# A change to a kernel

A Trainium2 kernel in raw Bass. Each change is traced through the code before it is run; then its result is given, and at the end why.

## The inputs

The reference program's inputs, by name, type and shape:

~~~text
x: float32 [6250, 256]
src: int32 [100000]
dst: int32 [100000]
edge_attr_256: float32 [100000, 256]
edge_attr_64: float32 [100000, 64]
edge_weight: float32 [100000]
L0_gnn_W: float32 [256, 256]
L0_gnn_att_src: float32 [4, 64]
L0_gnn_att_dst: float32 [4, 64]
L0_gnn_bias: float32 [256]
L0_gnn_prelu_a: float32 [1]
L1_gnn_W1: float32 [256, 256]
L1_gnn_b1: float32 [256]
L1_gnn_W2: float32 [256, 256]
L1_gnn_b2: float32 [256]
L1_gnn_gamma: float32 [256]
L1_gnn_beta: float32 [256]
L2_gnn_W: float32 [256, 256]
L2_gnn_b: float32 [256]
L3_gnn_Wq: float32 [256, 256]
L3_gnn_bq: float32 [256]
L3_gnn_Wk: float32 [256, 256]
L3_gnn_bk: float32 [256]
L3_gnn_Wv: float32 [256, 256]
L3_gnn_bv: float32 [256]
L3_gnn_We: float32 [64, 32]
L3_gnn_be: float32 [32]
L3_gnn_Wo: float32 [256, 256]
L3_gnn_bo: float32 [256]
L3_gnn_ln1_g: float32 [256]
L3_gnn_ln1_b: float32 [256]
L3_gnn_ln2_g: float32 [256]
L3_gnn_ln2_b: float32 [256]
L3_gnn_W1: float32 [256, 1024]
L3_gnn_b1: float32 [1024]
L3_gnn_W2: float32 [1024, 256]
L3_gnn_b2: float32 [256]
L3_gnn_alpha: float32 [1]
L3_gnn_beta: float32 [1]
~~~

## The kernel

This version passes the check below. Parts that the changes do not touch are left out, as marked.

~~~python
import numpy as np
from contextlib import ExitStack, contextmanager
import concourse.bass as bass
from concourse import mybir
F32 = mybir.dt.float32
I32 = mybir.dt.int32
BF16 = mybir.dt.bfloat16
ALU = mybir.AluOpType
ACT = mybir.ActivationFunctionType
AX = mybir.AxisListType
P = 128
N = 6250
E = 100000
D = 256
NODE_TILES = -(-N // P)
# ... lines 16 to 18 left out
SPARE_ROW = NODE_TILES * P
GROUP = 4
RING = 4
STEPS = -(-(EDGE_TILES + NODE_TILES - 1) // (GROUP * RING)) * GROUP * RING
PASSES = STEPS // (GROUP * RING)
SEL_TILES = 7
IDX_ROWS = SEL_TILES * P
EA_TILES = STEPS - (NODE_TILES - 1)
EDGE_D, HEAD_D = 64, 32
# ... lines 28 to 30 left out
HALF = STEPS // 2
# ... lines 32 to 36 left out
    def sem(name):
        held.append(nc.alloc_semaphore(name=name))
        return held[-1]
# ... lines 40 to 43 left out
class Chain:
    def __init__(self, eng, sem, base=0):
        self.eng, self.sem, self.base, self.n = eng, sem, base, 0
    def tick(self, ins):
        ins.then_inc(self.sem, 1)
        self.n += 1
        return ins
    def wait(self):
        self.eng.wait_ge(self.sem, self.base + self.n)
    def then(self, ins):
        self.tick(ins)
        self.wait()
def long_loop(eng, start, end):
    return eng.bass.Fori(start, end, engines=bass.OrderedEngineSet([eng.engine]), hint_back_edge=True)
def passes(eng, count):
    yield 0
    with eng.Fori(1, count) as it:
        yield it
# ... lines 62 to 66 left out
def wait_if_any(eng, sem, count):
    if not isinstance(count, int) or count > 0:
        eng.wait_ge(sem, count)
def one_ahead(eng, nc, table, top, ahead, now, depth=1):
    def one_pass(it, last):
        steps = None
        if table is not None:
            steps = load_indices(nc, eng, table, it * (RING * GROUP), RING * GROUP, top)
        for q in range(RING):
            if q + depth < RING:
                ahead(it, q + depth)
            elif not last:
                ahead(it + 1, q + depth - RING)
            now(it, q, steps)
    for q in range(depth):
        ahead(0, q)
    one_pass(0, False)
    with eng.Fori(1, PASSES - 1) as it:
        one_pass(it, False)
    one_pass(PASSES - 1, True)
def load_indices(nc, eng, row, at, count, top):
    _, values = nc.values_load_multi_w_load_instructions(
        row[0:1, bass.ds(at, count)], engines=[eng.engine], min_val=0, max_val=top,
        skip_runtime_bounds_check_because="step tables are built in range by prepare()")
    return values
# ... lines 92 to 95 left out
    def sb(name, shape, dt=F32):
        return ctx.enter_context(nc.sbuf_tensor(name, shape, dt))
    def dram(name, shape, dt=F32):
        return nc.dram_tensor(name, shape, dt, kind="Internal").ap()
    k.lane = sb("lane", [P, 1])
    k.iota = sb("iota", [P, P])
    k.ident = sb("ident", [P, P])
    k.src_idx = sb("src_idx", [P, STEPS], I32)
    k.src = sb("src_f", [P, STEPS])
    k.dloc = sb("dloc", [P, STEPS])
    k.keep = sb("keep", [P, STEPS])
    k.weight = sb("weight", [P, STEPS])
    k.first_gap = sb("first_gap", [P, STEPS], BF16)
    k.last_gap = sb("last_gap", [P, STEPS], BF16)
    k.ones_row = sb("ones_row", [1, P])
    k.step_j = sb("step_j", [1, STEPS], I32)
    k.step_i = sb("step_i", [1, STEPS], I32)
    k.psum = ctx.enter_context(nc.psum_tensor("psum", [P, 8, 512], F32))
# ... lines 114 to 122 left out
    k.edge_rows = dram("edge_rows", (STEPS // GROUP, P, GROUP * HEAD_D))
    k.gcn = [dram(f"gcn{a}", (NP, D)) for a in range(GROUP)]
# ... lines 125 to 132 left out
def staged(stages, unrolled=False):
    def loop(eng):
        def one_pass(it):
            for b in range(PAIRS):
                for lag, run in stages:
                    if b >= lag:
                        if not (isinstance(it, int) and it == NODE_PASSES):
                            run(it, b - lag)
                    elif not (isinstance(it, int) and it == 0):
                        run(it - 1, b - lag + PAIRS)
# ... lines 143 to 152 left out
def transpose_pair(pe, psum_bank, rows, ident, halves=2):
# ... lines 154 to 158 left out
def prepare(nc, k, src, dst, weight, gcn_bias, x, w, att_src, att_dst, bias):
    with ExitStack() as ctx:
        def sb(name, shape, dt=F32):
            return ctx.enter_context(nc.sbuf_tensor(name, shape, dt))
        sem = ctx.enter_context(semaphores(nc))
        raw = sb("p_raw", [P, 2, SEL_TILES, P], I32)
        spare = k.acc[:].rearrange("p t w -> p (t w)")
        tiles = spare[:, 0:SEL_TILES * 3 * P].rearrange("p (c a l) -> p c a l", c=SEL_TILES, a=3)
        spare = spare[:, SEL_TILES * 3 * P:]
# ... lines 168 to 173 left out
        last = sb("p_last", [NODE_TILES, 1])
        left = sb("p_left", [NODE_TILES, STEPS])
        jrow = sb("p_jrow", [P, STEPS])
        irow = sb("p_irow", [P, STEPS])
# ... lines 178 to 180 left out
        spare = spare[:, SEL_TILES * STEPS:]
# ... lines 182 to 202 left out
        rows_stored, tables_stored = sem("p_rows_stored"), sem("p_tables_stored")
# ... lines 204 to 484 left out
def gat_edges(nc, k):
    H = 4
    SB = P // H
    BLOCKS = STEPS // SB
    GB = SB // GROUP
# ... lines 490 to 494 left out
    with ExitStack() as ctx:
        def sb(name, shape, dt=F32):
            return ctx.enter_context(nc.sbuf_tensor(name, shape, dt))
        sem = ctx.enter_context(semaphores(nc))
# ... lines 499 to 501 left out
        spread = [sb(f"e0_spread{b}", [P, GROUP * P], BF16) for b in range(2)]
        onehot = [sb(f"e0_onehot{b}", [P, GROUP, P]) for b in range(2)]
# ... lines 504 to 517 left out
        idx_ready, passed = sem("e0_idx_ready"), sem("e0_passed")
# ... lines 519 to 566 left out
        def _(act):
# ... lines 568 to 576 left out
            for it in ends_apart(act, ROUNDS):
                for u in range(2):
                    n = it * 2 + u
                    start = isinstance(it, int) and it == 0 and u == 0
                    for q in range(GB):
# ... lines 582 to 585 left out
                        if q == 3 and not (isinstance(it, int) and it == ROUNDS - 1):
                            act.wait_ge(gathered[u], (it + 1) * (16 * SB))
                            act.copy(idx[u][:], k.src_idx[:, bass.ds((n + 2) * SB, SB)]).then_inc(idx_ready, 1)
# ... lines 589 to 658 left out
        def _(dve):
            OPS = 13
# ... lines 661 to 663 left out
            setup = Chain(dve, cleared)
# ... lines 665 to 668 left out
            setup.wait()
# ... lines 670 to 681 left out
            def mark(n, q):
                wait_if_any(dve, summed, n * SB + (q - 1) * GROUP + 2 * SB)
                one_hot(dve, k, onehot[q % 2], n * GB + q).then_inc(onehot_ready, 1)
# ... lines 685 to 692 left out
            def rescale(n, j):
                at = k.acc[:, bass.ds(j, 1), :].rearrange("p o w -> p (o w)")
                dve.wait_ge(added, n * NADD + GROUP)
                dve.tensor_tensor(at[:, 0:D].rearrange("p (h c) -> p h c", h=H),
                                  at[:, 0:D].rearrange("p (h c) -> p h c", h=H),
                                  scale[:].unsqueeze(2).to_broadcast([P, H, D // H]), ALU.mult).then_inc(added, 1)
                dve.tensor_tensor(at[:, D:D + H], at[:, D:D + H], scale[:], ALU.mult).then_inc(added, 1)
            def add_group(n, q, js):
                for s in range(GROUP):
                    st = q * GROUP + s
                    dve.wait_ge(summed, n * SB + st + 1 + 2 * SB)
                    dve.wait_ge(added, n * NADD + 2 + st + GROUP)
# ... lines 705 to 786 left out
            last = BLOCKS - 1
# ... lines 788 to 798 left out
def one_hot(dve, k, out, g):
    return dve.tensor_tensor(out[:], k.iota[:].unsqueeze(1).to_broadcast([P, GROUP, P]),
                             k.dloc[:, bass.ds(g * GROUP, GROUP)].unsqueeze(2).to_broadcast([P, GROUP, P]),
                             ALU.is_equal)
def flat(t):
    return t.rearrange("p t d -> p (t d)")
def over_tiles(row, width=D):
    return row.unsqueeze(1).to_broadcast([P, 2, width])
def norm_stats(dve, ch, value, stats, mean_var, var_ready):
    for t in range(2):
        ch.tick(dve.bn_stats(stats[:, t, :], value[:, t, :]))
    ch.wait()
# ... lines 811 to 813 left out
        ins = dve.bn_aggr(mean_var[:, t, :], stats[:, t, :])
    ins.then_inc(var_ready, 1)
def norm_apply(dve, ch, out, value, mean_var, std):
# ... lines 817 to 820 left out
    ch.wait()
def norm_scale(dve, ch, mean_var, std, shift):
    ch.then(dve.reciprocal(std[:], std[:]))
    ch.then(dve.scalar_tensor_tensor(out=shift[:], in0=mean_var[:, :, 0], scalar=-1.0, in1=std[:],
                                     op0=ALU.mult, op1=ALU.mult))
def norm_rows(act, out, value, std, shift):
    for t in range(2):
        ins = act.activation(out[:, t, :], value[:, t, :], ACT.Identity, bias=shift[:, t:t + 1], scale=std[:, t:t + 1])
    return ins
def gat_finish(nc, k, x, slope):
    H = 4
    with ExitStack() as ctx:
        def sb(name, shape, dt=F32):
            return ctx.enter_context(nc.sbuf_tensor(name, shape, dt))
        sem = ctx.enter_context(semaphores(nc))
# ... lines 836 to 840 left out
        B = range(PAIRS)
# ... lines 842 to 848 left out
        shift = [sb(f"n1_shift{b}", [P, 2]) for b in B]
        consts, diff_ready, exps_ready, coef_ready, chain = (
            sem(f"n1_{n}") for n in ("consts", "diff_ready", "exps_ready", "coef_ready", "chain"))
# ... lines 852 to 871 left out
        def _(pool):
            for m in range(NT // 2):
                pool.wait_ge(out_ready, m + 1 + CREDIT)
                pool.dma_start(pair(k.x1, m), k.acc[:, 2 * m:2 * m + 2, 0:D]).then_inc(stored, 16)
# ... lines 876 to 904 left out
        def _(dve):
# ... lines 906 to 938 left out
            def combine(it, b):
# ... lines 940 to 943 left out
                ch.wait()
# ... lines 945 to 960 left out
def gin_edges(nc, k, src_cols, edge_attr):
# ... lines 962 to 968 left out
    with ExitStack() as ctx:
        def sb(name, shape, dt=F32):
            return ctx.enter_context(nc.sbuf_tensor(name, shape, dt))
        sem = ctx.enter_context(semaphores(nc))
# ... lines 973 to 976 left out
        onehot = [sb(f"g_onehot{b}", [P, GROUP, P]) for b in range(2)]
        turns = sb("g_turns", [1, STEPS])
        slot_at, part_at, base_at = (sb(f"g_{n}", [1, STEPS], I32) for n in ("slot_at", "part_at", "base_at"))
# ... lines 980 to 982 left out
        src_landed, slots_ready, slot_chain, idx_ready, passed, moved, added, msg_ready = (
            sem(f"g_{n}") for n in ("src_landed", "slots_ready", "slot_chain", "idx_ready", "passed", "moved", "added",
# ... lines 985 to 1019 left out
        def _(pool):
            def gather(t, n):
# ... lines 1022 to 1025 left out
                pool.sem_inc(passed, 1)
# ... lines 1027 to 1035 left out
        def _(act):
            act.sem_inc(msg_ready, RING)
            act.wait_ge(src_landed, 16)
            act.copy(idx[:], tile_src[:, 0:BATCHES * BATCH * GROUP]).then_inc(idx_ready, BATCHES)
# ... lines 1040 to 1068 left out
        def _(dve):
# ... lines 1070 to 1085 left out
            dve.tensor_scalar(odd, odd, float(GROUP), None, ALU.add).then_inc(slots_ready, 1)
            def mark(at):
                dve.wait_ge(summed, at.g + 1)
                one_hot(dve, k, onehot[at.q % 2], at.g).then_inc(onehot_ready, 1)
# ... lines 1090 to 1094 left out
            def sum_group(at, j):
                dve.wait_ge(summed, at.g + 1 + 2)
                dve.wait_ge(stepped, at.g + 2)
                to = k.acc[:, bass.ds(j, GROUP), :]
# ... lines 1099 to 1114 left out
        def _(pe):
            pe.sem_inc(summed, 2)
            pe.wait_ge(slots_ready, 2)
            for r, h in walk(pe):
                for q in range(ROUND):
# ... lines 1120 to 1122 left out
                    if q % 2 == 0:
                        m = load_indices(nc, pe, slot_at, at.g * GROUP, 2 * GROUP, RING_TILES - 1)
                        to = load_indices(nc, pe, part_at, at.g * GROUP, 2 * GROUP, 2 * GROUP - 1)
# ... lines 1126 to 1132 left out
                    for s in range(GROUP):
                        st = q % 2 * GROUP + s
# ... lines 1135 to 1145 left out
def gin_nodes(nc, k, w1, b1, w2, b2, gamma, beta, w_next):
    with ExitStack() as ctx:
        def sb(name, shape, dt=F32):
            return ctx.enter_context(nc.sbuf_tensor(name, shape, dt))
        sem = ctx.enter_context(semaphores(nc))
        B = range(PAIRS)
# ... lines 1152 to 1162 left out
        shift = [sb(f"n2_shift{b}", [P, 2]) for b in B]
# ... lines 1164 to 1166 left out
        (z_turned, z_copied, mixed, hidden_ready, h_done, h_taken, inner_var, inner_std, var_ready,
         std_ready, scale_ready, out_ready, out_turned, out_copied, next_done, support_ready) = (sem(f"n2_{n}") for n in (
             "z_turned", "z_copied", "mixed", "hidden_ready", "h_done", "h_taken", "inner_var",
# ... lines 1170 to 1172 left out
        setup, outer_chain, inner_chain, norm_chain = (
            sem(f"n2_{n}") for n in ("setup", "outer_chain", "inner_chain", "norm_chain"))
# ... lines 1175 to 1177 left out
        def _(sp):
# ... lines 1179 to 1183 left out
            for it in passes(sp, NODE_PASSES):
# ... lines 1185 to 1189 left out
        def _(pool):
# ... lines 1191 to 1194 left out
            def store(it, b):
                m = it * PAIRS + b
                pool.wait_ge(out_ready, m + 1 + PAIRS)
                pool.dma_start(pair(k.gcn[0], m), out[b][:]).then_inc(stored[b], 16)
# ... lines 1199 to 1202 left out
        def _(act):
# ... lines 1204 to 1208 left out
            def copy_z(it, b):
                act.wait_ge(z_turned, it * PAIRS + b + 1)
                act.copy(flat(turned_sb[b][:]), k.psum[:, Z_BANK, :]).then_inc(z_copied, 1)
            def hide(it, b):
                act.wait_ge(mixed, it * PAIRS + b + 1)
# ... lines 1214 to 1223 left out
            def copy_out(it, b):
                act.wait_ge(out_turned, it * PAIRS + b + 1)
                act.copy(flat(turned_sb[b][:]), k.psum[:, OUT_BANK, :]).then_inc(out_copied, 1)
            def keep_support(it, b):
                m = it * PAIRS + b
                act.wait_ge(next_done, m + 1)
                act.copy(k.support[:, bass.ds(2 * m, 2), :],
                         k.psum[:, NEXT_BANK + b % BANKS, :].rearrange("p (t d) -> p t d", t=2)
                         ).then_inc(support_ready, 1)
            def norm_out(it, b):
# ... lines 1234 to 1236 left out
                norm_rows(act, out[b], y[b], std[b], shift[b]).then_inc(out_ready, 1)
# ... lines 1238 to 1240 left out
        def _(pe):
# ... lines 1242 to 1248 left out
            def turn_z(it, b):
                m = it * PAIRS + b
                pe.wait_ge(z_copied, m + 1)
                turn_pair(pe, k.psum[:, Z_BANK], k.acc[:, 2 * m:2 * m + 2, 0:D], k.ident[:]).then_inc(z_turned, 1)
            def mix(it, b):
# ... lines 1254 to 1261 left out
                ins.then_inc(mixed, 1)
# ... lines 1263 to 1267 left out
            def turn_out(it, b):
# ... lines 1269 to 1271 left out
                turn_pair(pe, k.psum[:, OUT_BANK], out[b], k.ident[:]).then_inc(out_turned, 1)
# ... lines 1273 to 1277 left out
            staged([(2, project), (5, support), (0, turn_z), (1, mix), (4, turn_out)], unrolled=True)(pe)
        @block.vector
        def _(dve):
            dve.sem_inc(out_ready, PAIRS)
            dve.sem_inc(h_taken, BANKS)
            dve.memset(eps[:], LN_EPS).then_inc(setup, 1)
            dve.wait_ge(setup, 1)
            dve.wait_ge(consts, 16 * 7)
            def residual(it, b):
                m = it * PAIRS + b
                ch = Chain(dve, inner_chain, m * 5)
# ... lines 1289 to 1297 left out
                assert ch.n == 5
            def inner_norm(it, b):
                m = it * PAIRS + b
                ch = Chain(dve, norm_chain, m * 8)
# ... lines 1302 to 1304 left out
                dve.wait_ge(beta_added, m + 1)
                ch.then(dve.tensor_tensor(y[b][:], y[b][:], xin[b][:], ALU.add))
                norm_stats(dve, ch, y[b], stats[b], mean_var[b], var_ready)
                assert ch.n == 8
            def out_scale(it, b):
                m = it * PAIRS + b
                ch = Chain(dve, outer_chain, m * 2)
                dve.wait_ge(std_ready, m + 1)
                norm_scale(dve, ch, mean_var[b], std[b], shift[b])
                dve.sem_inc(scale_ready, 1)
# ... lines 1315 to 1348 stand in the diff
        def _(sp):
            sp.dma_start(we_sb[:], we).then_inc(we_landed, 16)
            def load_feat(g, q):
                wait_if_any(sp, rows_done, g - RING + 1)
                i = load_indices(nc, sp, k.step_i, g * GROUP, GROUP, EA_TILES - 1)
                for s in range(GROUP):
                    sp.dma_start(feat[q][0:EDGE_D, s, :], edge_feat[:, bass.ds(i[s] * P, P)]
                                 ).then_inc(feat_landed[q], 16)
            def store_rows(g, q):
                sp.wait_ge(rows_copied, g + 1 + 2)
                sp.dma_start(k.edge_rows[bass.ds(g, 1)].rearrange("o p n -> p (o n)"), edge_rows[q][:]
                             ).then_inc(rows_stored[q], 16)
            for it in passes(sp, PASSES):
# ... lines 1362 to 1368 stand in the diff
                    if not isinstance(it, int) or q >= BEHIND:
                        store_rows(g - BEHIND, (q - BEHIND) % RING)
            for g in range(PASSES * RING - BEHIND, PASSES * RING):
                store_rows(g, g % RING)
            for q in range(RING):
# ... lines 1374 to 1419 stand in the diff
                pe.wait_ge(built, g + 1 + RING)
                pe.wait_ge(mix_ready, g + 1)
                for s in range(GROUP):
                    ins = pe.matmul(k.psum[:, b, s * P:(s + 1) * P], onehot[b][:, s, :], same[b][:, s, :],
                                    start=True, stop=True)
                ins.then_inc(mixed, 1)
                pe.wait_ge(feat_landed[q], (it + 1) * (16 * GROUP))
                pe.wait_ge(rows_copied, g + 1)
                for s in range(GROUP):
# ... lines 1429 to 1439 stand in the diff
                                    k.support[:, bass.ds(j[q * GROUP + s], 1), :].rearrange("p o d -> p (o d)"),
                                    start=True, stop=True)
                ins.then_inc(spread, 1)
            one_ahead(pe, nc, k.step_j, NODE_TILES - 1, mix_group, spread_group)
        @block.scalar
# ... lines 1445 to 1488 stand in the diff
            return ctx.enter_context(nc.sbuf_tensor(name, shape, dt))
        sem = ctx.enter_context(semaphores(nc))
        B = range(PAIRS)
        ws = [sb(f"n3_w{n}", [P, 2, D]) for n in range(3)]
        eps = sb("n3_eps", [P, 1])
        norm_cols = sb("n3_norm_cols", [P, 2, 2])
        b_qkv = sb("n3_b_qkv", [1, 3 * D])
        b_rows = sb("n3_b_rows", [P, 3, D])
        sums = [sb(f"n3_sums{b}", [P, GROUP, 2, D]) for b in B]
# ... lines 1498 to 1505 left out
        shift = [sb(f"n3_shift{b}", [P, 2]) for b in B]
# ... lines 1507 to 1517 left out
        setup, sum_chain, norm_chain, next_chain, xn_chain = (
            sem(f"n3_{n}") for n in ("setup", "sum_chain", "norm_chain", "next_chain", "xn_chain"))
# ... lines 1520 to 1522 left out
        def _(sp):
# ... lines 1524 to 1528 left out
            def load(m, b):
                for a in range(GROUP):
                    sp.dma_start(sums[b][:, a], pair(k.gcn[a], m)).then_inc(landed[b], 16)
            for b in B:
                load(b, b)
            with sp.Fori(1, NODE_PASSES) as it:
# ... lines 1535 to 1553 left out
        def _(act):
# ... lines 1555 to 1562 left out
            def copy_turned(it, b):
                act.wait_ge(turned, it * PAIRS + b + 1)
                act.copy(flat(turned_sb[b % 3][:]), k.psum[:, b % BANKS, :]).then_inc(copied, 1)
            def norm_out(it, b):
                act.wait_ge(out_scaled, it * PAIRS + b + 1)
                wait_if_any(act, stored[b], it * 16)
                norm_rows(act, out[b], y[b], std[b], shift[b]).then_inc(out_ready, 1)
            def norm_xn(it, b):
                act.wait_ge(xn_scaled, it * PAIRS + b + 1)
                wait_if_any(act, kv_stored[b], it * 16)
                norm_rows(act, xn[b], out[b], std[b], shift[b]).then_inc(xn_ready, 1)
            staged([(1, norm_out), (2, norm_xn), (0, root), (1, next_root), (2, copy_turned)])(act)
        @block.tensor
        def _(pe):
# ... lines 1577 to 1583 left out
            for n in range(3):
                ins = pe.matmul(k.psum[:, QKV_BANK + n, 0:D], k.ones_row[:], b_qkv[:, n * D:(n + 1) * D],
# ... lines 1586 to 1589 left out
            def turn_xn(it, b):
# ... lines 1591 to 1593 left out
                turn_pair(pe, k.psum[:, b % BANKS], xn[b], k.ident[:]).then_inc(turned, 1)
# ... lines 1595 to 1608 left out
        def _(dve):
            dve.sem_inc(kv_ready, BANKS)
            ch = Chain(dve, setup)
# ... lines 1612 to 1616 left out
            ch.wait()
# ... lines 1618 to 1621 left out
            ch.wait()
# ... lines 1623 to 1625 left out
            def add_sums(it, b):
                m = it * PAIRS + b
                ch = Chain(dve, sum_chain, m * 5)
# ... lines 1629 to 1631 left out
                ch.then(dve.tensor_tensor(flat(y[b]), flat(y[b]), flat(sums[b][:, 1]), ALU.add))
# ... lines 1633 to 1665 left out
def att_edges(nc, k):
    H = 8
    DH = D // H
    SB = P // H
    BLOCKS = STEPS // SB
    GB = SB // GROUP
# ... lines 1672 to 1679 left out
    WEIGH, SUM, ADD = 6, 7, 8
# ... lines 1681 to 1684 left out
    with ExitStack() as ctx:
        def sb(name, shape, dt=F32):
            return ctx.enter_context(nc.sbuf_tensor(name, shape, dt))
        sem = ctx.enter_context(semaphores(nc))
# ... lines 1689 to 1691 left out
        edge_rows = [sb(f"s3_edge_rows{q}", [P, GROUP * DH]) for q in range(GB)]
        spread = [sb(f"s3_spread{b}", [P, GROUP * P]) for b in range(2)]
        apart = sb("s3_apart", [P, GROUP, P], BF16)
        onehot = [sb(f"s3_onehot{b}", [P, GROUP, P]) for b in range(2)]
        one, minus_lane = sb("s3_one", [P, 1]), sb("s3_minus_lane", [P, 1])
# ... lines 1697 to 1704 left out
        limit = sb("s3_limit", [2, 1])
# ... lines 1706 to 1740 left out
        class Group:
            def __init__(self, n, q, by=0):
                q += by
                self.q = q % GB
                shift = q // GB
# ... lines 1746 to 1760 left out
        def _(sp):
            sp.wait_ge(cleared, SETUP)
# ... lines 1763 to 1770 left out
            def load_tables(at):
                wait_if_any(sp, back_ready, at.n)
                sp.dma_start(stop[:], k.rows_stop[bass.ds(at.n * SB, SB), :].unsqueeze(0)
                             .to_broadcast([H, SB, P + 1])).then_inc(tables_landed, 16)
                for a in range(2):
                    begin = at.n * SB if a == 0 else (STEPS - SB) - at.n * SB
                    for to, row, lo in ((join, a, 1), (gap, 2 + a, 0)):
                        sp.dma_start(to[a:a + 1, :, lo:lo + SB],
                                     k.rows_link[row:row + 1, bass.ds(begin, SB)].unsqueeze(1)
                                     .to_broadcast([1, H, SB])).then_inc(tables_landed, 16)
# ... lines 1781 to 1792 left out
        def _(pool):
            def gather(at):
# ... lines 1795 to 1797 left out
                pool.sem_inc(passed, 1)
                for s in range(GROUP):
                    st = at.q * GROUP + s
                    pool.indirect_dma_start(rows[at.u][:, st, 0:2 * D], None, k.kv,
                                            bass.IndirectOffsetOnAxis(ap=idx[at.u][:, st:st + 1], axis=0)
                                            ).then_inc(gathered[at.slot], 16)
# ... lines 1804 to 1818 left out
        def _(act):
            act.wait_ge(cleared, SETUP)
            for u in range(2):
                act.copy(idx[u][:], k.src_idx[:, u * SB:(u + 1) * SB]).then_inc(idx_ready, 1)
# ... lines 1823 to 1834 left out
            def move_rows(at):
                act.wait_ge(rows_landed[at.q], (at.n + 1) * 16)
                act.copy(k.psum[:, EP, 0:GROUP * DH], edge_rows[at.q][:]).then_inc(rows_moved, 1)
            def part(at):
# ... lines 1839 to 1864 left out
            def next_index(at):
                wait_if_any(act, reduced, (at.n - 2) * GB)
                act.copy(idx[at.u][:], k.src_idx[:, bass.ds(at.n * SB, SB)]).then_inc(idx_ready, 1)
# ... lines 1868 to 1892 left out
        def _(pe):
            pe.wait_ge(cleared, SETUP)
# ... lines 1895 to 1915 left out
            def turn(at):
                pe.wait_ge(logit_ready, at.n + 1)
                pe.transpose(link[:, 0:P], logit[at.u][:].rearrange("p h s -> p (h s)"), k.ident[:]).then_inc(turned, 1)
# ... lines 1919 to 1937 left out
            for n in periods(pe):
                for q in range(GB):
                    done = block_before(n, 1)
# ... lines 1941 to 1951 left out
        def _(dve):
# ... lines 1953 to 1965 left out
            ch.wait()
# ... lines 1967 to 1974 left out
            def add_features(at):
                dve.wait_ge(gathered[at.slot], (at.turn + 1) * (16 * GROUP))
                to = keys(at).rearrange("p s (h c) -> p s h c", h=H)
                ep = k.psum[:, EP, 0:GROUP * DH].rearrange("p (s c) -> p s c", s=GROUP)
                dve.tensor_tensor(to, to, ep.unsqueeze(2).to_broadcast([P, GROUP, H, DH]), ALU.add).then_inc(ep_added, 1)
# ... lines 1980 to 2002 left out
            def carry_on(at):
                dve.wait_ge(ends_ready, at.n + 1)
                dve.tensor_scalar(ends_in[:, :, 0], far[:, :, SB], limit[:, 0:1], None, ALU.min).then_inc(far_chain, 1)
# ... lines 2006 to 2030 left out
            def rescale(at, j):
                to = sums_of(j)
                dve.wait_ge(weight_ready, 2 * at.n + 2)
                wait_if_any(dve, added, at.n * NADD)
                dve.tensor_tensor(to[:, 0:D].rearrange("p (h c) -> p h c", h=H),
                                  to[:, 0:D].rearrange("p (h c) -> p h c", h=H),
                                  scale.unsqueeze(2).to_broadcast([P, H, DH]), ALU.mult).then_inc(added, 1)
                dve.tensor_tensor(to[:, D:W], to[:, D:W], scale, ALU.mult).then_inc(added, 1)
            def add_step(at, s, j):
                if not at.live:
                    return
                st = at.q * GROUP + s
                dve.wait_ge(summed, at.g * GROUP + s + 1)
                dve.wait_ge(added, at.n * NADD + 2 + st)
                to = sums_of(j[s])
                dve.scalar_tensor_tensor(out=to, in0=to, scalar=k.keep[:, bass.ds(at.g * GROUP + s, 1)],
                                         in1=k.psum[:, s, 0:W], op0=ALU.mult, op1=ALU.add).then_inc(added, 1)
            for n in periods(dve):
                for q in range(GB):
                    at, done, sums = Group(n, q), block_before(n, 1), Group(n, q, -ADD)
# ... lines 2051 to 2084 left out
def att_nodes(nc, k, wo, w1, w2, b1, rows, mixes, out_dram):
# ... lines 2086 to 2088 left out
    with ExitStack() as ctx:
        def sb(name, shape, dt=F32):
            return ctx.enter_context(nc.sbuf_tensor(name, shape, dt))
        sem = ctx.enter_context(semaphores(nc))
        B = range(PAIRS)
# ... lines 2094 to 2117 left out
        setup, attn_chain, xn_chain, ff_chain, out_chain = (
            sem(f"n4_{n}") for n in ("setup", "attn_chain", "xn_chain", "ff_chain", "out_chain"))
# ... lines 2120 to 2157 left out
        def _(act):
# ... lines 2159 to 2161 left out
            def copy_avg(it, b):
                act.wait_ge(avg_turned, it * PAIRS + b + 1 + 2)
                act.copy(flat(turned_sb[b][:]), k.psum[:, AVG_BANK, :]).then_inc(avg_copied, 1)
# ... lines 2165 to 2167 left out
            def copy_xn(it, b):
                act.wait_ge(xn_turned, it * PAIRS + b + 1)
                act.copy(flat(turned_sb[b][:]), k.psum[:, XN_BANK, :]).then_inc(xn_copied, 1)
# ... lines 2171 to 2184 left out
        def _(pe):
# ... lines 2186 to 2197 left out
            def mix(it, b):
# ... lines 2199 to 2210 left out
            def turn_avg(it, b):
# ... lines 2212 to 2214 left out
                turn_pair(pe, k.psum[:, AVG_BANK], avg[b % 3], k.ident[:]).then_inc(avg_turned, 1)
# ... lines 2216 to 2225 left out
            def turn_xn(it, b):
# ... lines 2227 to 2229 left out
                turn_pair(pe, k.psum[:, XN_BANK], y[b], k.ident[:]).then_inc(xn_turned, 1)
            staged([(1, project), (0, turn_avg), (3, mix), (2, turn_xn), (4, ff_rows)])(pe)
        @block.vector
        def _(dve):
# ... lines 2234 to 2236 left out
            ch = Chain(dve, setup)
            ch.tick(dve.memset(eps[:], LN_EPS))
            ch.then(dve.memset(k.acc[:, NODE_TILES:NT, :], 0.0))
            ch.then(dve.tensor_scalar(share[:], k.acc[:, :, D:D + H], 1e-30, None, ALU.max))
# ... lines 2241 to 2243 left out
            def residual(it, b):
                m = it * PAIRS + b
                ch = Chain(dve, attn_chain, m * 5)
# ... lines 2247 to 2254 left out
                assert ch.n == 5
            def inner_norm(it, b):
                m = it * PAIRS + b
                ch = Chain(dve, xn_chain, m * 5)
# ... lines 2259 to 2263 left out
                assert ch.n == 5
            def add_ff(it, b):
                m = it * PAIRS + b
                ch = Chain(dve, ff_chain, m * 6)
# ... lines 2268 to 2276 left out
                assert ch.n == 6
            def outer_norm(it, b):
                m = it * PAIRS + b
                ch = Chain(dve, out_chain, m * 3)
# ... lines 2281 to 2284 left out
                assert ch.n == 3
            staged([(1, residual), (2, inner_norm), (5, outer_norm), (4, add_ff)])(dve)
def build(nc, a, out):
    with ExitStack() as ctx:
        def scope(name, shape, dt=F32):
            return nc.sbuf_tensor(name, shape, dt)
        k = allocate(nc, ctx)
        with scope("acc", [P, NT, D + 9]) as k.acc:
            with scope("is_last", [P, STEPS]) as k.is_last, scope("anti", [P, P]) as k.anti:
                with scope("att", [P, NT, 8]) as k.att:
                    with scope("att16", [P, NT, 4, 3], BF16) as k.att16:
                        prepare(nc, k, a["src"], a["dst"], a["weight"], a["l2_b"], a["x"], a["l0_w"], a["l0_att_src"],
# ... lines 2297 to 2302 stand in the diff
                gin_nodes(nc, k, a["l1_w1"], a["l1_b1"], a["l1_w2"], a["l1_b2"], a["l1_gamma"], a["l1_beta"], a["l2_w"])
                gcn_edges(nc, k, a["edge_feat"], a["l3_we"])
        with scope("queries_sums", [P, NT + 1, D + 8]) as k.shared:
            k.q, k.acc = k.shared[:, 1:NT + 1, 0:D], k.shared[:, 0:NT, :]
            gcn_nodes(nc, k, a["l3_ln1_g"], a["l3_ln1_b"], a["l3_wq"], a["l3_wk"], a["l3_wv"],
                      a["l3_bqkv"])
            att_edges(nc, k)
            att_nodes(nc, k, a["l3_wo"], a["l3_w1"], a["l3_w2"], a["l3_b1"], a["l3_rows"], a["l3_mixes"], out)
def padded(array, rows, value):
    out = np.full((rows, *array.shape[1:]), value, array.dtype)
    out[:array.shape[0]] = array
    return out
def layout(i):
# ... lines 2316 to 2321 left out
    return {
        "x": padded(i["x"], NP, 0), "src": index("src", 0), "dst": index("dst", DST_PAD),
        "src_cols": np.ascontiguousarray(index("src", 0)[:TILE_COLS].T),
        "weight": index("edge_weight", 0), "edge_attr": padded(i["edge_attr_256"], EA_TILES * P, 0),
        "edge_feat": np.ascontiguousarray(padded(i["edge_attr_64"], EA_TILES * P, 0).T),
# ... lines 2327 to 2339 left out
def kernel(**inputs):
# ... lines 2341 to 2347 left out
    build(nc, a, out)
    r = run_bass_kernel_spmd(nc, [{f"in_{name}": v for name, v in arrays.items()}], core_ids=[0])
    return r.results[0]["out_x"][:N]
~~~

## The check

Each version is built for the chip and then run in the instruction-level simulator with its race detector on. The run must end, and the outputs must be finite and agree with the reference within bounds. A version can fail by a data race, a semaphore race, a deadlock, NaN or inf, wrong values, a read of memory that it has not written, or a refusal by the build. The simulator fills memory that was never written with NaN and refuses most reads of bytes that still belong to an earlier tile. The race detector takes semaphore waits and drains, with what follows from them, as order. Queue order serves between TensorE's matmuls and transposes, except in the row-tile case below; on another engine it does not order a compute instruction's write after an earlier compute instruction's read, whatever the distance. It also counts as data races, when nothing orders them, two engines on one PSUM bank and 32-partition quadrant, reads included; two matmuls from different row tiles of one tiling mode into one bank and quadrant; and two Pool instructions in which different Q7 cores both read or both write the same 16 partitions, the cores being counted from each operand's start partition. A wait on an engine's compute instruction covers its earlier compute instructions. Most reads of SBUF or PSUM bytes last written under another tensor's name are refused, padding included.

## Change 1, to the kernel above

~~~diff
--- before.py
+++ after.py
@@ -1315,34 +1315,54 @@
                 assert ch.n == 2
             staged([(4, out_scale), (3, inner_norm), (2, residual)])(dve)
 def gcn_edges(nc, k, edge_feat, we):
+    SLOTS_KEPT = 64
+    TILE_PASSES = EA_TILES // (GROUP * RING)
+    LAP = SLOTS_KEPT // (RING * GROUP)
     with ExitStack() as ctx:
         def sb(name, shape, dt=F32):
             return ctx.enter_context(nc.sbuf_tensor(name, shape, dt))
         sem = ctx.enter_context(semaphores(nc))
-        away = sb("c_away", [P, STEPS])
+        srow = [k.spare[:, q * GROUP * P:(q + 1) * GROUP * P].rearrange("p (s l) -> p s l", s=GROUP) for q in range(RING)]
+        spare = k.spare[:, RING * GROUP * P:]
+        onehot = [spare[:, b * GROUP * P:(b + 1) * GROUP * P].rearrange("p (s l) -> p s l", s=GROUP) for b in range(2)]
+        spare = spare[:, 2 * GROUP * P:]
+        same = [spare[:, b * GROUP * P:(b + 1) * GROUP * P].rearrange("p (s l) -> p s l", s=GROUP) for b in range(2)]
+        spare = spare[:, 2 * GROUP * P:]
+        dump = [spare[:, b * GROUP * P:(b + 1) * GROUP * P].rearrange("p (s l) -> p s l", s=GROUP) for b in range(2)]
+        spare = spare[:, 2 * GROUP * P:]
+        mix = [spare[:, b * GROUP * P:(b + 1) * GROUP * P] for b in range(2)]
+        spare = spare[:, 2 * GROUP * P:]
+        irow = spare[:, 0:STEPS]
+        spare = spare[:, STEPS:]
+        away, again, row_i = (spare[:, n * STEPS:(n + 1) * STEPS] for n in range(3))
+        row_i = row_i[0:1, :]
+        spare = spare[:, 3 * STEPS:]
+        feat = [spare[0:EDGE_D + 1, q * GROUP * P:(q + 1) * GROUP * P].rearrange("p (s l) -> p s l", s=GROUP)
+                for q in range(RING)]
         earlier = sb("c_earlier", [P, P])
-        srow = [sb(f"c_srow{q}", [P, GROUP, P]) for q in range(RING)]
-        onehot = [sb(f"c_onehot{b}", [P, GROUP, P]) for b in range(2)]
-        same = [sb(f"c_same{b}", [P, GROUP, P]) for b in range(2)]
-        dump = [sb(f"c_dump{b}", [P, GROUP, P]) for b in range(2)]
         before = [sb(f"c_before{b}", [P, GROUP]) for b in range(2)]
-        shift = [sb(f"c_shift{b}", [P, GROUP]) for b in range(2)]
-        target = [sb(f"c_target{q}", [P, GROUP], I32) for q in range(RING)]
-        mix = [sb(f"c_mix{b}", [P, GROUP * P]) for b in range(2)]
-        update = [sb(f"c_update{q}", [P, GROUP, D]) for q in range(RING)]
+        shift = [sb(f"c_shift{q}", [P, GROUP]) for q in range(RING)]
+        update = sb("c_update", [P, SLOTS_KEPT, D])
+        target = sb("c_target", [P, SLOTS_KEPT], I32)
+        slot_at = sb("c_slot_at", [1, STEPS], I32)
+        limit = sb("c_limit", [P, 2])
+        until = sb("c_until", [P, 2])
+        done_at = sb("c_done_at", [1, 2 * P], I32)
+        one = sb("c_one", [P, 1])
         we_sb = sb("c_we", [EDGE_D + 1, HEAD_D])
-        feat = [sb(f"c_feat{q}", [EDGE_D + 1, GROUP, P]) for q in range(RING)]
         edge_rows = [sb(f"c_edge_rows{q}", [P, GROUP * HEAD_D]) for q in range(RING)]
         we_landed, ones_ready = sem("c_we_landed"), sem("c_ones_ready")
         feat_landed = [sem(f"c_feat_landed{q}") for q in range(RING)]
         rows_stored = [sem(f"c_rows_stored{q}") for q in range(RING)]
         rows_done, rows_copied = sem("c_rows_done"), sem("c_rows_copied")
-        ROWS_BANK, BEHIND = 6, 3
+        ROWS_BANK, BEHIND, TABLE_BANK = 6, 3, 2
         srow_landed = [sem(f"c_srow_landed{q}") for q in range(RING)]
         scattered = [sem(f"c_scattered{a}") for a in range(GROUP)]
-        setup, chain, passed = sem("c_setup"), sem("c_chain"), sem("c_passed")
-        built, target_ready, mixed, mix_ready, spread, update_ready = (
-            sem(f"c_{n}") for n in ("built", "target_ready", "mixed", "mix_ready", "spread", "update_ready"))
+        setup, chain, tables, passed = sem("c_setup"), sem("c_chain"), sem("c_tables"), sem("c_passed")
+        built, mixed, mix_ready, spread, accumulated = (
+            sem(f"c_{n}") for n in ("built", "mixed", "mix_ready", "spread", "accumulated"))
+        row_ready, row_spread, cleared = sem("c_row_ready"), sem("c_row_spread"), sem("c_cleared")
+        until_ready, until_turned, done_ready = sem("c_until_ready"), sem("c_until_turned"), sem("c_done_ready")
         block = ctx.enter_context(nc.Block())
         src_rows = k.rows_src.rearrange("(o s) l -> o (s l)", o=1)
         @block.sync
@@ -1362,7 +1382,7 @@
                 for q in range(RING):
                     g = it * RING + q
                     sp.wait_ge(built, g + 1)
-                    sp.dma_start(srow[q][:].rearrange("p s l -> p (s l)"),
+                    sp.dma_start(srow[q].rearrange("p s l -> p (s l)"),
                                  src_rows[:, bass.ds(g * (GROUP * P), GROUP * P)].partition_broadcast(P)
                                  ).then_inc(srow_landed[q], 16)
                     load_feat(g, q)
@@ -1374,46 +1394,100 @@
                 sp.wait_ge(rows_stored[q], 16 * PASSES)
         @block.vector
         def _(dve):
-            OPS = RING * 6
             FIRST = 3
-            ch = Chain(dve, chain)
-            ch.tick(dve.tensor_scalar(away[:], k.src[:], -1.0, float(SPARE_ROW), ALU.mult, ALU.add))
+            OPS = GROUP + 1
+            dve.sem_inc(built, RING)
+            dve.sem_inc(accumulated, 2)
+            dve.tensor_copy(row_i, k.step_i[:]).then_inc(row_ready, 1)
+            ch = Chain(dve, setup)
+            ch.tick(dve.tensor_scalar(away, k.src[:], -1.0, float(SPARE_ROW), ALU.mult, ALU.add))
             ch.then(dve.tensor_scalar(earlier[:], k.iota[:], k.lane[:, 0:1], None, ALU.is_lt))
-            ch.then(dve.tensor_scalar(away[:], away[:], k.lane[:, 0:1], None, ALU.add))
+            ch.then(dve.tensor_scalar(away, away, k.lane[:, 0:1], None, ALU.add))
             assert ch.n == FIRST
-            dve.sem_inc(built, RING)
-            for it in passes(dve, PASSES):
-                ch = Chain(dve, chain, it * OPS + FIRST)
+            def build(it, q):
+                g = it * RING + q
+                b = q % 2
+                ch = Chain(dve, chain, g * OPS)
+                dve.wait_ge(mixed, g + 1)
+                one_hot(dve, k, onehot[b], g)
+                dve.wait_ge(srow_landed[q], (it + 1) * 16)
+                for s in range(GROUP):
+                    st = g * GROUP + s
+                    dve.tensor_scalar(same[b][:, s, :], srow[q][:, s, :], k.src[:, bass.ds(st, 1)],
+                                      k.weight[:, bass.ds(st, 1)], ALU.is_equal, ALU.mult)
+                    ch.tick(dve.scalar_tensor_tensor(
+                        out=dump[b][:, s, :], in0=srow[q][:, s, :], scalar=k.src[:, bass.ds(st, 1)],
+                        in1=earlier[:], op0=ALU.is_equal, op1=ALU.mult, accum_out=before[b][:, s:s + 1]))
+                ch.wait()
+                dve.sem_inc(built, 1)
+                ch.tick(dve.scalar_tensor_tensor(out=shift[q][:], in0=before[b][:], scalar=0.5,
+                                                 in1=away[:, bass.ds(g * GROUP, GROUP)],
+                                                 op0=ALU.is_gt, op1=ALU.mult))
+                assert ch.n == OPS
+            def make_tables():
+                ch = Chain(dve, tables)
+                ch.tick(dve.memset(one[:], 1.0))
+                ch.tick(dve.tensor_scalar(slot_at[:], k.step_i[:], SLOTS_KEPT - 1, None, ALU.bitwise_and))
+                dve.wait_ge(row_spread, 1)
+                for n in range(2):
+                    ch.tick(dve.tensor_copy(irow[:, n * HALF:(n + 1) * HALF], k.psum[:, TABLE_BANK + n, 0:HALF]))
+                for n in range(2):
+                    ch.tick(dve.tensor_scalar(limit[:, n:n + 1], k.lane[:], float(GROUP),
+                                              float(GROUP - 1 + n * GROUP * P), ALU.mult, ALU.add))
+                ch.wait()
+                for n in range(2):
+                    ch.then(dve.scalar_tensor_tensor(out=again, in0=irow, scalar=limit[:, n:n + 1],
+                                                     in1=one[:].to_broadcast([P, STEPS]), op0=ALU.is_le, op1=ALU.mult,
+                                                     accum_out=until[:, n:n + 1]))
+                dve.sem_inc(until_ready, 1)
+                ch.tick(dve.memset(again[:, 0:1], 0.0))
+                ch.then(dve.tensor_tensor(again[:, 1:STEPS], irow[:, 1:STEPS], irow[:, 0:STEPS - 1], ALU.is_equal))
+                dve.wait_ge(until_turned, 1)
+                dve.tensor_scalar(done_at[:], k.psum[0:1, TABLE_BANK + 2, 0:2 * P], 2.0, 2.0, ALU.mult, ALU.add
+                                  ).then_inc(done_ready, 1)
+            def accumulate(it, q, slots):
+                g = it * RING + q
+                dve.wait_ge(chain, (g + 1) * OPS)
+                dve.wait_ge(passed, g * GROUP + GROUP)
+                dve.wait_ge(spread, g + 1 + 2)
+                for s in range(GROUP):
+                    st = g * GROUP + s
+                    slot = slots[q * GROUP + s]
+                    dve.wait_ge(accumulated, st * 2 + 2)
+                    dve.tensor_tensor(target[:, bass.ds(slot, 1)], shift[q][:, s:s + 1], k.src[:, bass.ds(st, 1)],
+                                      ALU.add).then_inc(accumulated, 1)
+                    to = update[:, bass.ds(slot, 1), :].rearrange("p o d -> p (o d)")
+                    dve.scalar_tensor_tensor(
+                        out=to, in0=to, scalar=again[:, bass.ds(st, 1)],
+                        in1=k.psum[:, 2 + 2 * (q % 2) + s // 2, (s % 2) * D:(s % 2 + 1) * D],
+                        op0=ALU.mult, op1=ALU.add).then_inc(accumulated, 1)
+            def one_pass(it, last):
+                slots = load_indices(nc, dve, slot_at, it * (RING * GROUP), RING * GROUP, SLOTS_KEPT - 1)
                 for q in range(RING):
-                    g = it * RING + q
-                    b = q % 2
-                    dve.wait_ge(mixed, g + 1)
-                    one_hot(dve, k, onehot[b], g)
-                    dve.wait_ge(srow_landed[q], (it + 1) * 16)
-                    for s in range(GROUP):
-                        st = g * GROUP + s
-                        dve.tensor_scalar(same[b][:, s, :], srow[q][:, s, :], k.src[:, bass.ds(st, 1)],
-                                          k.weight[:, bass.ds(st, 1)], ALU.is_equal, ALU.mult)
-                        ch.tick(dve.scalar_tensor_tensor(
-                            out=dump[b][:, s, :], in0=srow[q][:, s, :], scalar=k.src[:, bass.ds(st, 1)],
-                            in1=earlier[:], op0=ALU.is_equal, op1=ALU.mult, accum_out=before[b][:, s:s + 1]))
-                    ch.wait()
-                    dve.sem_inc(built, 1)
-                    ch.then(dve.scalar_tensor_tensor(out=shift[b][:], in0=before[b][:], scalar=0.5,
-                                                     in1=away[:, bass.ds(g * GROUP, GROUP)],
-                                                     op0=ALU.is_gt, op1=ALU.mult))
-                    dve.wait_ge(passed, g * GROUP + GROUP)
-                    ch.tick(dve.tensor_tensor(target[q][:], shift[b][:], k.src[:, bass.ds(g * GROUP, GROUP)],
-                                                ALU.add))
-                    ch.wait()
-                    dve.sem_inc(target_ready, 1)
-                assert ch.n == OPS
+                    if q + 2 < RING:
+                        build(it, q + 2)
+                    elif not last:
+                        build(it + 1, q + 2 - RING)
+                    accumulate(it, q, slots)
+            build(0, 0)
+            make_tables()
+            build(0, 1)
+            dve.wait_ge(cleared, 4)
+            one_pass(0, False)
+            with dve.Fori(1, PASSES - 1) as it:
+                one_pass(it, False)
+            one_pass(PASSES - 1, True)
         @block.tensor
         def _(pe):
+            pe.sem_inc(mixed, 2)
+            pe.sem_inc(spread, 2)
+            pe.wait_ge(row_ready, 1)
+            for n in range(2):
+                ins = pe.matmul(k.psum[:, TABLE_BANK + n, 0:HALF], k.ones_row[:], row_i[:, n * HALF:(n + 1) * HALF],
+                                start=True, stop=True)
+            ins.then_inc(row_spread, 1)
             pe.wait_ge(we_landed, 16)
             pe.wait_ge(ones_ready, 1)
-            pe.sem_inc(mixed, 2)
-            pe.sem_inc(spread, 2)
             def mix_group(it, q):
                 g = it * RING + q
                 b = q % 2
@@ -1429,11 +1503,18 @@
                     ins = pe.matmul(k.psum[:, ROWS_BANK + b, s * HEAD_D:(s + 1) * HEAD_D], feat[q][:, s, :], we_sb[:],
                                     start=True, stop=True)
                 ins.then_inc(rows_done, 1)
+                if isinstance(g, int) and g == 0:
+                    pe.wait_ge(until_ready, 1)
+                    for n in range(2):
+                        ins = pe.matmul(k.psum[0:1, TABLE_BANK + 2, n * P:(n + 1) * P], until[:, n:n + 1], k.ident[:],
+                                        start=True, stop=True)
+                    ins.then_inc(until_turned, 1)
+                    pe.wait_ge(done_ready, 1)
             def spread_group(it, q, j):
                 g = it * RING + q
                 b = q % 2
                 pe.wait_ge(mix_ready, g + 1 + 2)
-                pe.wait_ge(update_ready, g + 1)
+                wait_if_any(pe, accumulated, (g - 1) * (2 * GROUP) + 2)
                 for s in range(GROUP):
                     ins = pe.matmul(k.psum[:, 2 + 2 * b + s // 2, (s % 2) * D:(s % 2 + 1) * D],
                                     mix[b][:, s * P:(s + 1) * P],
@@ -1445,44 +1526,47 @@
         def _(act):
             act.sem_inc(mix_ready, 2)
             act.sem_inc(rows_copied, 2)
-            act.sem_inc(update_ready, 2)
-            def copy_mix(it, q):
-                g = it * RING + q
-                b = q % 2
-                act.wait_ge(mixed, g + 1 + 2)
-                act.wait_ge(spread, g + 1)
-                act.copy(mix[b][:], k.psum[:, b, :]).then_inc(mix_ready, 1)
-                act.wait_ge(rows_done, g + 1)
-                wait_if_any(act, rows_stored[q], it * 16)
-                act.copy(edge_rows[q][:], k.psum[:, ROWS_BANK + b, 0:GROUP * HEAD_D]).then_inc(rows_copied, 1)
-            def copy_update(it, q, _):
-                g = it * RING + q
-                b = q % 2
-                act.wait_ge(spread, g + 1 + 2)
-                act.wait_ge(passed, g * GROUP + GROUP)
-                act.copy(flat(update[q][:]), flat(k.psum[:, 2 + 2 * b:4 + 2 * b, :])).then_inc(update_ready, 1)
-            one_ahead(act, nc, None, None, copy_mix, copy_update)
+            for it in passes(act, PASSES):
+                for q in range(RING):
+                    g = it * RING + q
+                    b = q % 2
+                    act.wait_ge(mixed, g + 1 + 2)
+                    act.wait_ge(spread, g + 1)
+                    act.copy(mix[b], k.psum[:, b, :]).then_inc(mix_ready, 1)
+                    act.wait_ge(rows_done, g + 1)
+                    wait_if_any(act, rows_stored[q], it * 16)
+                    act.copy(edge_rows[q][:], k.psum[:, ROWS_BANK + b, 0:GROUP * HEAD_D]).then_inc(rows_copied, 1)
         @block.gpsimd
         def _(pool):
             for q in range(RING):
                 ins = pool.memset(feat[q][EDGE_D:EDGE_D + 1, :, :], 1.0)
             ins.then_inc(ones_ready, 1)
-            pool.sem_inc(passed, (RING - 1) * GROUP)
-            for it in passes(pool, PASSES):
+            pool.wait_ge(ones_ready, 1)
+            pool.sem_inc(passed, SLOTS_KEPT - GROUP)
+            for n in range(4):
+                part = SLOTS_KEPT // 4
+                pool.memset(update[:, n * part:(n + 1) * part, :], 0.0).then_inc(cleared, 1)
+                pool.wait_ge(cleared, n + 1)
+            pool.wait_ge(done_ready, 1)
+            def scatter_pass(it, lap_at):
+                done = [pool.value_load(done_at[0:1, bass.ds(it * RING + q, 1)], min_val=GROUP, max_val=2 * STEPS + 2)
+                        for q in range(RING)]
                 for q in range(RING):
                     g = it * RING + q
-                    b = q % 2
-                    pool.wait_ge(update_ready, g + 1 + 2)
-                    pool.wait_ge(target_ready, g + 1)
+                    pool.wait_ge(accumulated, done[q])
                     for a in range(GROUP):
+                        at = lap_at + q * GROUP + a
                         wait_if_any(pool, scattered[a], g * 16)
                         pool.sem_inc(passed, 1)
-                        pool.indirect_dma_start(k.gcn[a],
-                                                bass.IndirectOffsetOnAxis(ap=target[q][:, a:a + 1], axis=0),
-                                                update[q][:, a, :], None, compute_op=ALU.add
-                                                ).then_inc(scattered[a], 16)
+                        pool.indirect_dma_start(k.gcn[a], bass.IndirectOffsetOnAxis(ap=target[:, at:at + 1], axis=0),
+                                                update[:, at, :], None, compute_op=ALU.add).then_inc(scattered[a], 16)
+            for lap in passes(pool, TILE_PASSES // LAP):
+                for n in range(LAP):
+                    scatter_pass(lap * LAP + n, n * (RING * GROUP))
+            for it in range(TILE_PASSES // LAP * LAP, TILE_PASSES):
+                scatter_pass(it, it % LAP * (RING * GROUP))
             for a in range(GROUP):
-                pool.wait_ge(scattered[a], 16 * PASSES * RING)
+                pool.wait_ge(scattered[a], 16 * TILE_PASSES * RING)
 def gcn_nodes(nc, k, gamma, beta, wq, wk, wv, bqkv):
     with ExitStack() as ctx:
         def sb(name, shape, dt=F32):
@@ -2297,6 +2381,7 @@
                                 a["l0_att_dst"], a["l0_bias"])
                         gat_edges(nc, k)
                     gat_finish(nc, k, a["x"], a["l0_slope"])
+            k.spare = k.acc[:].rearrange("p t w -> p (t w)")
             k.acc = k.acc[:, :, 0:D]
             gin_edges(nc, k, a["src_cols"], a["edge_attr"])
             with scope("support", [P, NT, D]) as k.support:
~~~

### Trace

1. Hunks in order.
- `gcn_edges` head: `srow`, `onehot`, `same`, `dump`, `mix`, `irow`, `away`, `again`, `row_i` and `feat` become views of `k.spare`. `update` grows to 64 slots. New: `slot_at`, `limit`, `until`, `done_at`, `one`. New semaphores: `tables`, `accumulated`, `row_*`, `until_*`, `done_ready`, `cleared`.
- SP: only the `srow` view.
- Vector: `build` two groups ahead, `make_tables`, `accumulate` from PSUM banks 2 to 5.
- PE: table matmuls in banks 2, 3, 4; `spread_group` waits on `accumulated`.
- ACT: `copy_update` is gone.
- Pool: one scatter per edge tile instead of per step, waiting on loaded counts.
- `build`: `k.spare` is the flattened `acc`.

2. Constants. NODE_TILES = 49 and EDGE_TILES should be 782 (its line is left out), so STEPS = 832, PASSES = 52, EA_TILES = 784, TILE_PASSES = 49, LAP = 4, HALF = 416. The views take 2048 + 4·1024 + 832 + 3·832 + 2048 = 11520 words. With NT at least 50, `acc` has at least 13250 words. It fits.

3. SBUF space. Taking NT = 50: `acc` 53000 B, `support` 51200, printed constants about 28200. In `gcn_edges`: `update` 65536, `slot_at` 3328, `done_at` 1024, `edge_rows` 2048, the rest about 1000. The sum is near 205400. The Trainium skill's SBUF page gives about 208 KiB usable, 212992 B. Roughly 7 KiB remain. Allocations at the left-out lines cannot be added, so this is a residual risk only.

4. Is `acc` dead here? `gin_nodes` reads `k.acc` in `turn_z`; `gcn_edges` reads `k.support`, and afterwards `queries_sums` replaces `acc`. The views keep the tensor's own name, and each is written before use: `srow` and `feat` by DMA, the ones row by Pool, `away`, `onehot`, `same`, `dump`, `row_i`, `irow`, `again` by Vector, `mix` by ACT.

5. Table start-up. Vector copies `step_i` to `row_i` and raises `row_ready`. PE spreads it into banks 2 and 3 (416 columns each) and raises `row_spread`. PE then does `mix_group(0,0)` in banks 0 and 6, waits `until_ready`, writes bank 4, raises `until_turned`, and waits `done_ready`. Could this cycle? `mix_group(0,0)` needs `built` >= 5, given by 4 + `build(0,0)`, which precedes `make_tables`. `build(0,0)` needs `mixed` >= 1, preset to 2 at PE's start, and `srow_landed[0]`, which SP issues at once. No cycle. The first `spread_group` into banks 2 and 3 follows `done_ready`, whose instruction comes after the `irow` copies and is itself the bank 4 read. No bank collision.

6. Operands there. `until` [128,1] against `ident` gives [1,128] per half; both groups in bank 4 use `start=True` on disjoint columns and nothing accumulates later. `limit` is 4p + 3 + 512n, so `until[p,n]` counts steps with tile <= 4(p+128n)+3, and `done_at` = 2·count + 2. The largest index is 195 of 256. Chains wait before `irow`, `limit`, `again` and `slot_at` are used. `bitwise_and` with 63 on int32 is bit-exact by the scalar-operands page; how the builder encodes the Python integer is not printed.

7. `build` chain: OPS = 4 + 1. Group g waits `chain` >= 5g+4 before reading `before` and raising `built`. Is `before[b]` overwritten while group g's shift reads it? Group g+1's wait, 5(g+1)+4, includes that fifth tick and precedes `build` g+2. Is `shift[q]` overwritten? `build` g+2 follows `accumulate` g-1, whose first wait on `accumulated`, >= 8(g-1)+2, means g-2 is complete. `onehot` and `same` wait `mixed` >= g+1, so mixes through g-2 are done. The unticked instructions are covered by the later tick's wait.

8. PSUM double buffer. `spread_group(g)` waits `accumulated` >= 8(g-1)+2, with 2 preset: groups through g-2 have all been consumed. g=0 skips the wait, and g=1 waits 2, the preset. `accumulate(g)` waits `spread` >= g+3 = 2 + (g+1). PE may write the other pair meanwhile. ACT holds only banks 0, 1, 6 and 7, where `mix_ready` and `rows_copied` gate PE.

9. Removed ACT waits: `spread` and `passed` before the update copy now stand in `accumulate`. ACT's own order is mixed, spread >= g+1, copy, rows. That protects `mix[b]` from group g-2.

10. Slot reuse. `passed` starts at 60; the nth increment follows completion of scatter n-5. `accumulate(g)` waits 4g+4, so n = 4g-56 and tiles through 4g-61 have landed. The greatest tile in group g is at most 4g+3 if step = tile + node tile, as the sizes imply; its old occupant is 4g-61. Exactly enough. Each `scattered[a]` has one transfer in flight, since `wait_if_any(pool, scattered[a], g * 16)` precedes the next.

11. Does that wait deadlock? It needs scatter 4g-57 reached, hence that tile complete. Its last step is at most 4g-57+48 = 4g-9, before group g. Middle, g=100: tile 343 ends by step 391, before 400. Last, g=207: 832 needs n=772; tile 771 ends by 819, before 828. It advances.

12. Lookahead loop. Vector's `build` g+2 needs mixes through g, which need builds through g; it also needs SP to reach g+2, whose `store_rows(g-1)` comes after the load. SP at g+1 stores g-2, already mixed; ACT's `rows_stored[q]` wait refers to g-6. Nothing points forward.

13. Values. `again` is zero at a tile's first step, so `update` restarts from PSUM; slots were cleared, thus finite, and Vector waits `cleared` >= 4. `target` is rewritten equally for each step of a tile if `src` is per tile. Duplicates go to SPARE_ROW + lane. Per-step scatters summed to the same total. Steps of one slot are ordered by `accumulated` >= 2st+2.

14. Pool. Slot `n*16+q*4+a` equals tile & 63 across 12 laps, and pass 48 uses slot 0 on. Total waits 16·196 match. The `feat` memsets start at partition 64 and the `update` memset at 0, so different Q7 cores write partitions 64–79; the added `pool.wait_ge(ones_ready, 1)` orders them, and `cleared` orders the rest. The scatter reads follow `accumulated >= done`, which covers both `target` and `update`.

15. Weighing. No fault follows from the printed lines. The riskiest access is Vector overwriting `update[slot]` and `target[slot]` while a scatter may read them; `dve.wait_ge(passed, g * GROUP + GROUP)` closes it with exact margin. Space, registers for 16 loaded slots and the integer immediate remain minor unknowns. The forecast is that the version passes.

Verdict before the run: it passes the check (chance of passing: 80 in 100).

### Result

The version passed the check. It also gave the right result on a Trainium2 chip.

## Why change 1 passed

A near version failed with a data race:

~~~text
RaceCondition: Serialization hazard (Pool instruction with Q7 core 0 writing SBUF partitions 64-79 then Pool instruction with Q7 core 4 writing SBUF partitions 64-79): the earlier instruction is Pool instruction #1734 and engine Pool is only synchronized with Pool instructions through #1730 when the current instruction issues; two Q7 cores both reading, or both writing, the same 16 SBUF partitions at the same time can corrupt data and hang the Pool engine (seen on trn2 hardware). Make the Pool engine wait for the earlier instruction's completion before it issues the current one.
Earlier instruction:
[cut]
~~~

From that version to this one:

~~~diff
--- before.py
+++ after.py
@@ -1542,8 +1542,10 @@
                 ins = pool.memset(feat[q][EDGE_D:EDGE_D + 1, :, :], 1.0)
             ins.then_inc(ones_ready, 1)
+            pool.wait_ge(ones_ready, 1)
             pool.sem_inc(passed, SLOTS_KEPT - GROUP)
             for n in range(4):
                 part = SLOTS_KEPT // 4
                 pool.memset(update[:, n * part:(n + 1) * part, :], 0.0).then_inc(cleared, 1)
+                pool.wait_ge(cleared, n + 1)
             pool.wait_ge(done_ready, 1)
             def scatter_pass(it, lap_at):
~~~

The easiest place to break was Pool's start-up. The loop over `pool.memset(feat[q][EDGE_D:EDGE_D + 1, :, :], 1.0)` writes an operand that starts at partition 64, so its core 0 serves partitions 64–79. The new `pool.memset(update[:, n * part:(n + 1) * part, :], 0.0)` starts at partition 0, so core 4 serves 64–79. The bytes differ, but the check counts two Pool instructions in which different cores write the same 16 partitions as a race, with cores counted from each operand's start. The Trainium skill's GPSIMD page adds that consecutive Pool instructions are no barrier between cores.

`pool.wait_ge(ones_ready, 1)` closes this: the increment rides on the last `feat` memset, and a wait on it covers the earlier ones.

The near version lacks that wait. Its message has exactly this shape: core 0 then core 4, both writing 64–79, with Pool synchronised only through #1730 and the earlier instruction #1734. The instruction listing is cut, so the pair is likely a `feat` memset and an `update` memset. `pool.wait_ge(cleared, n + 1)` separates memsets that all start at partition 0, where the core map agrees; a version without only that wait was not run.

The trace in hindsight. The forecast was right. Step 14 decided it: it named the start at 64 against the start at 0, the shared partitions 64–79 and the added wait, just what the near version's message shows. Recounted and holding: 11520 words of views, `passed` at 60 with old occupant 4g-61, 771+48 = 819 before 828, and 16·196 scatter increments. Step 15 ranked the slot overwrite as riskiest; its margin is exact, and the pass agrees.

Step 2's 782 edge tiles, step 3's NT = 50, step 10's step-to-tile relation and step 13's one `src` per tile rested on left-out lines. The result settles the doubts over space, the loaded slot registers, the integer immediate of `bitwise_and` and the values, both in the check and on the chip.

To carry over. When a change adds a Pool instruction beside another, count the Q7 cores from each operand's start partition. If different cores write the same 16 partitions, even at different bytes, look between them for a Pool wait that covers the earlier instruction, or a drain.
